# LSTM over 512 steps with residual, input projection by fast block multiplication

A Trainium2 kernel in Tile, and a series of changes to it. Each change is traced through the code, then its result is given.

The kernel runs a 512-step LSTM recurrence whose input projection is computed ahead of the steps in superblocks of 32 steps, each by 26 block products that are split again into seven TensorE products. Step `k` works on window `v = k + 4`: VectorE forms the operand sums and combines the results, ScalarE moves partial results between PSUM and SBUF, and finished rows go to DRAM through `store`. `fill_bias` writes the bias into an `xw` tile, `load_xw` accumulates the stored projection onto it, and `seed_first` and `seed_last` copy it into the `gates` banks, where the `h_part` matmuls add the recurrent term. Deferred vector work waits in `due` with a deadline window, and the Python lists `free` and `node_free` hand out its SBUF buffers. The first 48 steps are projected outside the superblocks, and the last 16 directly by `tail_products`; semaphores generated from the recorded tile accesses order the engines and the DMAs.

## The inputs

The reference program's inputs, by name, type and shape:

~~~text
x: float32 [32, 512, 512]
cond_1024: float32 [32, 512]
L0_cond_Wx: float32 [512, 2048]
L0_cond_Wh: float32 [512, 2048]
L0_cond_b: float32 [2048]
~~~

## The kernel

This version passes the check below.

~~~python
from bisect import insort
from contextlib import ExitStack
from itertools import count as count_from
import concourse.bass as bass
import concourse.tile as tile
from concourse import mybir
from concourse._compat import with_exitstack
F32 = mybir.dt.float32
AF = mybir.ActivationFunctionType
PSUM = bass.MemoryType.PSUM
DRAM = bass.MemoryType.DRAM
P = 128
B = 32
T = 512
NJ = 4
G = 4
IFG = 3 * P
ROW = 8
NROWS = T // ROW
C = 256
MO = 4
A_OPS = [('add', 2, 3), ('add', 1, 8), ('add', 0, 9), ('add', 6, 7), ('sub', 11, 0), ('sub', 6, 4), ('sub', 13, 2), ('sub', 12, 1), ('add', 1, 3), ('add', 13, 16), ('add', 5, 8), ('add', 3, 5), ('add', 4, 18), ('sub', 6, 0), ('sub', 4, 11), ('add', 5, 22), ('add', 19, 21), ('sub', 7, 19)]
A_OF = [0, 8, 0, 1, 9, 10, 11, 1, 12, 14, 15, 17, 16, 5, 13, 18, 2, 19, 20, 4, 21, 22, 23, 24, 25, 7]
B_OF = [[(2, 1), (3, 1)], [(6, 1)], [(3, 1), (0, -1)], [(4, 1), (6, 1)], [(0, 1), (6, 1)], [(0, 1)], [(1, 1), (3, 1)], [(7, 1), (4, -1)], [(5, 1), (7, 1), (1, -1), (3, -1), (4, -1), (6, -1)], [(3, 1), (0, -1)], [(4, 1), (6, 1), (5, -1), (7, -1)], [(0, 1), (7, -1)], [(4, 1), (0, -1)], [(5, 1)], [(3, 1), (7, -1)], [(2, 1), (1, -1), (6, -1)], [(2, 1), (6, -1)], [(1, 1), (6, 1), (2, -1), (5, -1)], [(2, 1), (1, -1)], [(1, 1)], [(0, 1), (2, 1), (5, 1), (7, 1), (1, -1), (3, -1), (4, -1), (6, -1)], [(1, 1), (3, 1), (7, -1)], [(7, 1)], [(1, 1), (4, 1), (6, 1), (2, -1), (5, -1), (7, -1)], [(4, 1), (7, -1)], [(5, 1), (7, 1), (1, -1), (3, -1)]]
C_OPS = [('sub', 4, 1), ('sub', 26, 3), ('sub', 26, 5), ('sub', 2, 28), ('sub', 3, 28), ('sub', 0, 29), ('add', 7, 29), ('sub', 6, 32), ('add', 3, 32), ('add', 33, 8), ('sub', 8, 0), ('sub', 9, 27), ('add', 35, 10), ('add', 7, 11), ('add', 37, 39), ('add', 27, 12), ('add', 39, 12), ('sub', 14, 40), ('add', 13, 15), ('add', 1, 15), ('sub', 16, 44), ('add', 1, 16), ('sub', 46, 17), ('sub', 45, 18), ('add', 13, 19), ('sub', 19, 49), ('sub', 20, 2), ('sub', 52, 42), ('sub', 21, 19), ('add', 6, 54), ('add', 14, 55), ('add', 14, 54), ('add', 53, 22), ('add', 55, 22), ('sub', 23, 17), ('add', 56, 60), ('add', 58, 61), ('add', 24, 61), ('add', 52, 63), ('add', 36, 63), ('sub', 25, 57), ('sub', 25, 65)]
C_OF = [30, 38, 31, 34, 41, 48, 47, 43, 62, 50, 51, 59, 64, 66, 67, 56]
R = len(A_OF)
PER = ROW * MO
HEAD = 6 * ROW
TAIL = 2 * ROW
NSB = (T - HEAD - TAIL) // PER
END = HEAD + NSB * PER
assert END + TAIL == T
LEAD = 28
NODES = 10
FIXED = 160
ROOM = 4300
FIRST_SUMS = 1200
BETWEEN = 1300
HEAD_ROOM = 5000
HALF_ROOM = 1500
COPIED = (23, 24, 25)
SLACK = [3, 3, 5, 8]
AHEAD = 5
def rows_by_use():
    found = []
    def visit(v):
        if v < 2 * MO:
            found.append(v // 2)
        else:
            visit(A_OPS[v - 2 * MO][1])
            visit(A_OPS[v - 2 * MO][2])
    for v in A_OF:
        visit(v)
    return list(dict.fromkeys(found))
ROWS_AT = rows_by_use()
UNITS = [(i, j) for i in range(1, HEAD // ROW) for j in range(NJ)]
RESIDENT = (0, 1, 5)
B_AT = [B_OF.index(b) for b in B_OF]
B_OPS = [
    (0, "add", 2, 3),
    -1,
    (2, "sub", 3, 0),
    -3,
    (3, "add", 4, 6),
    -4,
    (4, "add", 0, 6),
    -5,
    (6, "add", 1, 3),
    -7,
    (11, "sub", 0, 7),
    -12,
    (12, "sub", 4, 0),
    -13,
    (16, "sub", 2, 6),
    -17,
    (15, "sub", 24, 1),
    -16,
    (7, "sub", 7, 4),
    -8,
    (18, "sub", 2, 1),
    -19,
    (10, "sub", 6, 15),
    (10, "sub", 18, 5),
    -11,
    (23, "sub", 18, 26),
    -24,
    (24, "sub", 4, 7),
    -25,
    (17, "sub", 31, 32),
    -18,
    (14, "sub", 3, 7),
    -15,
    (21, "add", 22, 1),
    -22,
    (25, "sub", 5, 29),
    -26,
    (8, "sub", 33, 4),
    (8, "sub", 16, 6),
    -9,
    (20, "add", 16, 0),
    (20, "add", 28, 2),
    -21,
]
def check_sums():
    value = {b: {b: 1} for b in range(8)}
    for op in B_OPS:
        if isinstance(op, int):
            continue
        n, how, a, b = op
        total = dict(value[a])
        for block, sign in value[b].items():
            total[block] = total.get(block, 0) + (sign if how == "add" else -sign)
        value[8 + n] = {block: sign for block, sign in total.items() if sign}
    for n, terms in enumerate(B_OF):
        assert len(terms) == 1 or value[8 + B_AT[n]] == dict(terms)
check_sums()
def windows_of(k):
    return [k + 4]
START = windows_of(HEAD - LEAD)[0]
UNIT_AT = [u if u < NJ else NJ + (u - NJ) * (START - NJ - 1) // (len(UNITS) - NJ - 1) for u in range(len(UNITS))]
assert len(set(UNIT_AT)) == len(UNITS) and max(UNIT_AT) < START
def begin(n):
    half, at = divmod(n, R // 2)
    return PER // 2 * half + at + (at >= 5) + (at >= 9)
def streamed(n):
    return len(B_OF[n]) > 1 or B_OF[n][0][0] not in RESIDENT
LAST = START + PER * (NSB - 1) + begin(R - 1)
HALVES = LAST + 3 - 4
class Job:
    pass
@with_exitstack
def kernel_body(
    ctx: ExitStack,
    tc: tile.TileContext,
    x: bass.AP,
    h0: bass.AP,
    wx: bass.AP,
    wh: bass.AP,
    bias: bass.AP,
    out: bass.AP,
):
    nc = tc.nc
    const = ctx.enter_context(tc.tile_pool(name="const", bufs=1))
    xpool = ctx.enter_context(tc.tile_pool(name="xpool", bufs=7))
    spool = ctx.enter_context(tc.tile_pool(name="spool", bufs=4))
    rpool = ctx.enter_context(tc.tile_pool(name="rpool", bufs=1))
    upool = ctx.enter_context(tc.tile_pool(name="upool", bufs=1))
    opool = ctx.enter_context(tc.tile_pool(name="opool", bufs=2))
    work = ctx.enter_context(tc.tile_pool(name="work", bufs=1))
    dram = ctx.enter_context(tc.tile_pool(name="dram", bufs=1, space=DRAM))
    psum = ctx.enter_context(tc.tile_pool(name="psum", bufs=1, space=PSUM))
    gates = [psum.tile([P, G * P], F32, name=f"gates_{i}") for i in range(2)]
    accs = [psum.tile([P, 2, C], F32, name=f"acc_{i}") for i in range(2)]
    p5 = psum.tile([P, 2, C], F32, name="p5")
    pps = [psum.tile([P, 2, C], F32, name=f"pp_{i}") for i in range(3)]
    bias_t = const.tile([P, G * NJ], F32, name="bias_t")
    bias_sb = const.tile([P, G * P], F32, name="bias_sb")
    h_init = const.tile([P, NJ, B], F32, name="h_init")
    wh_sb = const.tile([P, NJ, NJ, 2 * C], F32, name="wh_sb")
    raw_sb = const.tile([P, 8, 4, C], F32, name="raw_sb")
    raw = [raw_sb[:, i] for i in range(8)]
    tt_ = [const.tile([P, 4, C], F32, name=f"t_{i}") for i in range(8)]
    rows, xw, stored = {}, {}, {}
    def load_row(i, a=0, b=ROW):
        if i not in rows:
            rows[i] = xpool.tile([P, ROW, NJ, B], F32, name=f"row_{i}", tag="row")
        nc.sync.dma_start(
            out=rows[i][:, a:b].rearrange("p t q b -> p (t q b)"),
            in_=x[i][:, a * P : b * P],
        )
    xr = {}
    def load_residual(t):
        m = xr[t] = xr[t + 1] = opool.tile([P, 2, NJ, B], F32, name=f"xr_{t}", tag="xr")
        i, a = divmod(t, ROW)
        nc.sync.dma_start(
            out=m.rearrange("p t q b -> p (t q b)"),
            in_=x[i][:, a * P : (a + 2) * P],
        )
    def load_raw(q):
        k, e = divmod(q, 2)
        nc.sync.dma_start(
            out=raw_sb[:, NJ * k : NJ * k + NJ, 2 * e : 2 * e + 2].rearrange("p j n c -> p j (n c)"),
            in_=wx[NJ * k : NJ * k + NJ, :, 2 * e * C : (2 * e + 2) * C].rearrange("j p c -> p j c"),
        )
    nc.scalar.dma_start(out=bias_t, in_=bias)
    c_init = work.tile([P, P], F32, name="c_init", tag="c", bufs=2)
    nc.vector.memset(c_init, 0.0)
    load_row(0, 0, 4)
    for q in range(4):
        load_raw(q)
    load_row(0, 4, 8)
    load_row(1)
    nc.sync.dma_start(out=h_init.rearrange("p q b -> p (q b)"), in_=h0)
    for k in range(NJ):
        nc.sync.dma_start(out=wh_sb[:, k].rearrange("p j c -> p (j c)"), in_=wh[:, k])
    load_residual(0)
    load_row(2)
    def t_sums(i):
        w, t = raw[i], tt_[i]
        return [
            lambda: nc.vector.tensor_sub(t[:, 0::3], w[:, 1::2], w[:, 0:2]),
            lambda: nc.vector.tensor_sub(t[:, 1], w[:, 3], t[:, 0]),
            lambda: nc.vector.tensor_sub(t[:, 2], w[:, 2], t[:, 1]),
        ]
    def raw_factor(i, s):
        return raw[i][:, {1: 0, 2: 2, 3: 3}[s]] if s in (1, 2, 3) else tt_[i][:, {4: 2, 5: 0, 6: 1, 7: 3}[s]]
    PLACE = {1: (0, 0), 5: (0, 1), 6: (0, 2), 4: (1, 0), 7: (1, 1), 2: (1, 2), 3: (1, 3)}
    kept = {
        n: (
            dram.tile([P, 3 * C], F32, name=f"keep_a_{n}"),
            dram.tile([P, 4 * C], F32, name=f"keep_b_{n}"),
        )
        for n in range(R)
        if streamed(n) and B_AT[n] == n
    }
    def keep(n, blocks, differences):
        a, b = (t.rearrange("p (n c) -> p n c", c=C) for t in kept[n])
        for to, part in (
            (a[:, 0:1], blocks[0]),
            (a[:, 1:3], differences[:, 0:2]),
            (b[:, 0:2], differences[:, 2:4]),
            (b[:, 2:4], blocks[1]),
        ):
            nc.sync.dma_start(out=to, in_=part)
    def ring(n, name):
        return (
            rpool.tile([P, 3, C], F32, name=f"wa_{name}", tag="wa", bufs=3),
            rpool.tile([P, 4, C], F32, name=f"wb_{name}", tag="wb", bufs=4),
        )
    def push_factors():
        v = nc.vector
        made, ops, done = {}, [], []
        def outer(n, how, a, b, part):
            if n not in made:
                made[n] = ring(n, f"make_{n}")
            def source(u):
                if part == 2:
                    return tt_[u] if u < 8 else made[u - 8][1]
                if u < 8:
                    return raw[u][:, 0:1] if part == 0 else raw[u][:, 2:4]
                return made[u - 8][0][:, 0:1] if part == 0 else made[u - 8][0][:, 1:3]
            (v.tensor_add if how == "add" else v.tensor_sub)(source(8 + n), source(a), source(b))
        for n in range(R):
            if streamed(n) and len(B_OF[n]) == 1:
                i = B_OF[n][0][0]
                ops.append((0, lambda n=n, i=i: keep(n, (raw[i][:, 0:1], raw[i][:, 2:4]), tt_[i])))
        for op in B_OPS:
            if isinstance(op, int):
                n = -1 - op
                ops.append((0, lambda n=n: keep(n, (made[n][0][:, 0:1], made[n][0][:, 1:3]), made[n][1])))
            else:
                for part, columns in ((0, C), (1, 2 * C), (2, 4 * C)):
                    ops.append((columns, lambda op=op, part=part: outer(*op, part)))
        for i, (columns, fn) in enumerate(ops):
            def go(fn=fn):
                fn()
                done.append(fn)
            push(2 + (START - 6) * i // len(ops), columns, go, lambda _, i=i: len(done) == i)
    def inner_sums(a, s):
        v = nc.vector
        return [s[:, g] for g in range(4)], [
            lambda: v.tensor_add(s[:, 0], a(1, 0), a(1, 1)),
            lambda: v.tensor_sub(s[:, 1], s[:, 0], a(0, 0)),
            lambda: v.tensor_sub(s[:, 2], a(0, 0), a(1, 0)),
            lambda: v.tensor_sub(s[:, 3], a(0, 1), s[:, 1]),
        ]
    def block(src):
        return lambda g, e: src[:, 4 * g : 4 * g + 4, e]
    def raw_block(i, k):
        return rows[i][:, :, 2 * k : 2 * k + 2]
    due, order = [], count_from(0)
    def push(window, columns, fn, ready):
        insort(due, (window, next(order), columns, fn, ready))
    def run_due(v, room):
        i = spent = 0
        while i < len(due):
            window, _, columns, fn, ready = due[i]
            if window > v and (columns + FIXED > room - spent or not ready(v)):
                i += 1
                continue
            assert ready(window)
            due.pop(i)
            fn()
            spent += columns + FIXED
            i = 0
        return spent
    nodes, node_uses = {}, {}
    node_pairs = [const.tile([P, 2, ROW, 2, B], F32, name=f"nodes_{i}") for i in range(NODES // 2)]
    node_free = [pair[:, e] for pair in node_pairs[:3] for e in range(2)]
    def node(sb, v):
        if v < 2 * MO:
            return raw_block(HEAD // ROW + MO * sb + v // 2, v % 2)
        return nodes[sb, v]
    def node_done(sb, v):
        if v < 2 * MO:
            return
        node_uses[sb, v] -= 1
        if node_uses[sb, v] == 0:
            node_free.append(nodes.pop((sb, v)))
    NODE_USES = [A_OF.count(v) for v in range(2 * MO + len(A_OPS))]
    for _, a, b in A_OPS:
        NODE_USES[a] += 1
        NODE_USES[b] += 1
    def push_sums(job, sb, n):
        def want(v):
            if v < 2 * MO or (sb, v) in node_uses:
                return
            how, a, b = A_OPS[v - 2 * MO]
            want(a)
            want(b)
            node_uses[sb, v] = NODE_USES[v]
            def make():
                dst = nodes[sb, v] = node_free.pop(0)
                fn = nc.vector.tensor_add if how == "add" else nc.vector.tensor_sub
                fn(dst, node(sb, a), node(sb, b))
                node_done(sb, a)
                node_done(sb, b)
            push(
                job.w,
                4 * P,
                make,
                lambda _: len(node_free) > 0 and all(u < 2 * MO or (sb, u) in nodes for u in (a, b)),
            )
        want(A_OF[n])
        s = job.sums = [None] * 4
        def push_sum(i, fn):
            def go():
                s[i] = spool.tile([P, 4, B], F32, name=f"s{i}_{sb}_{n}", tag=f"s{i}", bufs=(4, 6, 4, 4)[i])
                fn(nc.vector, block(node(sb, A_OF[n])))
            push(
                job.w + i,
                P,
                go,
                lambda v: v + 1 >= job.w + i
                and (A_OF[n] < 2 * MO or (sb, A_OF[n]) in nodes)
                and (i % 2 == 0 or s[i // 2] is not None),
            )
        push_sum(0, lambda v, a: v.tensor_add(s[0], a(1, 0), a(1, 1)))
        push_sum(1, lambda v, a: v.tensor_sub(s[1], s[0], a(0, 0)))
        push_sum(2, lambda v, a: v.tensor_sub(s[2], a(0, 0), a(1, 0)))
        push_sum(3, lambda v, a: v.tensor_sub(s[3], a(0, 1), s[1]))
    def left(a, s, sums):
        if s in (1, 2, 4):
            return a(*{1: (0, 0), 2: (0, 1), 4: (1, 1)}[s])
        return sums[{5: 0, 6: 1, 7: 2, 3: 3}[s]]
    jobs = {}
    count = 0
    def new_job(w, late5=False):
        nonlocal count
        job = Job()
        job.w, job.w5 = w, w + late5
        job.acc = accs[w % 2][:, w // 2 % 2]
        job.pp = pps[2 * count % 3], pps[(2 * count + 1) % 3]
        count += 1
        jobs[w] = job
        return job
    def product(job, s):
        dst = {
            1: job.acc,
            6: job.acc,
            7: job.acc,
            5: p5[:, 0],
            2: job.pp[0][:, 0],
            3: job.pp[0][:, 1],
            4: job.pp[1][:, 0],
        }[s]
        for m, (a, w) in enumerate(job.factors(s)):
            for t in range(4):
                nc.tensor.matmul(
                    dst[t * B : (t + 1) * B],
                    a[:, t],
                    w,
                    start=s in (1, 5) and m == 0,
                    stop=True,
                    skip_group_check=True,
                )
    def products(v):
        for late, ss in ((4, (4,)), (2, (7,)), (0, (1,)), (1, (6,)), (0, (5,)), (1, (5,)), (3, (2, 3))):
            job = jobs.get(v - late)
            for s in ss if job else ():
                if s != 5 or job.w5 == v:
                    product(job, s)
                if s == 4:
                    job.release()
    def evacuate(v, room):
        taken = run_due(v - 0.5, FIRST_SUMS)
        for half, late in ((1, 5), (0, 4)):
            job = jobs.get(v - late)
            if job:
                taken += job.finish(half)
        job = jobs.get(v - 1)
        if job:
            job.pu = upool.tile([P, 2, C], F32, name=f"pu_{job.w}", tag="pu", bufs=4)
            nc.scalar.copy(job.pu[:, 0], job.acc)
        for job in (jobs.get(v - 1), jobs.get(v - 2)):
            if job and job.w5 == v - 1:
                job.p5 = upool.tile([P, C], F32, name=f"p5_{job.w}", tag="p5", bufs=4)
                nc.scalar.copy(job.p5, p5[:, 0])
        job = jobs.get(v - 2)
        if job:
            nc.vector.tensor_add(job.pu[:, 1], job.acc, job.p5)
            taken += C + FIXED
        job = jobs.get(v - 3)
        if job:
            taken += run_due(v, min(room - taken, BETWEEN))
            nc.scalar.copy(job.pp[0], job.pu)
            nc.scalar.copy(job.pp[1][:, 0], job.acc)
            nc.vector.tensor_add(job.pp[1][:, 1], job.acc, job.p5)
            taken += C + FIXED
        return taken
    spare = [const.tile([P, 2, 2 * C], F32, name="slot")]
    free = []
    unit_free = spare + [pair.rearrange("p m t e b -> p m (t e b)") for pair in node_pairs[3:]]
    others = [t for i in range(8) if i not in RESIDENT for t in (raw[i], tt_[i])]
    def head_done():
        free.extend(t.rearrange("p (h n) c -> p h (n c)", h=2) for t in others)
        free.extend(spare)
        free.extend(spool.tile([P, 2, 2 * C], F32, name=f"slot_h{i}", tag="sums", bufs=2) for i in range(2))
        node_free.extend(pair[:, e] for pair in node_pairs[3:] for e in range(2))
    def store(i, j, f):
        if i not in stored:
            stored[i] = dram.tile([ROW, P, 2 * C], F32, name=f"xw_{i}", tag="xw", bufs=8)
        to = stored[i].rearrange("(g t) p c -> t p g c", g=2)
        for t in range(4):
            nc.sync.dma_start(out=to[t, j * B : (j + 1) * B], in_=f[t * B : (t + 1) * B])
    def finish_unit(job, i, j):
        def finish(half):
            if half == 0:
                job.f = unit_free.pop(0)
            nc.scalar.copy(job.f[:, half], job.pp[half].rearrange("p n c -> p (n c)"))
            if half:
                store(i, j, job.f)
                unit_free.append(job.f)
            return 0
        return finish
    ready = list(range(R))
    for _, a, b in C_OPS:
        ready.append(max(ready[a], ready[b]))
    by_ready = {n: [R + i for i in range(len(C_OPS)) if ready[R + i] == n] for n in range(R)}
    uses = [0] * len(ready)
    copied = set()
    for i, (_, a, b) in enumerate(C_OPS):
        n = ready[R + i]
        uses[a] += 1
        uses[b] += 1
        for v, other in ((a, b), (b, a)):
            if v < R and (v != n or other == v or n in COPIED):
                copied.add(v)
    for v in C_OF:
        uses[v] += 1
        if v < R:
            copied.add(v)
    users = {v: [R + i for i, (_, a, b) in enumerate(C_OPS) if v in (a, b)] for v in range(len(ready))}
    at_half = set()
    for v in range(len(ready) - 1, R - 1, -1):
        n = ready[v]
        if (n in C_OPS[v - R][1:] and n not in COPIED) or any(ready[u] == n and (u in at_half) for u in users[v]):
            at_half.add(v)
    def done_at(n):
        return begin(n) + 4
    limit = {}
    for v in range(len(ready) - 1, R - 1, -1):
        n = ready[v]
        limit[v] = min(
            [limit[u] if u not in at_half else done_at(ready[u]) for u in users[v]]
            + [done_at(n) + 1 + SLACK[at // NJ] for at, u in enumerate(C_OF) if u == v]
        )
        if v not in at_half and limit[v] < done_at(n) + 2:
            at_half.add(v)
    sums, left_uses, moved = {}, {}, set()
    def last_use(sb, v):
        return [u for u in (C_OPS[v - R][1:] if v >= R else ()) if left_uses.get((sb, u)) == 1 and u not in C_OF]
    def slot(sb, v):
        ends = last_use(sb, v)
        if ends:
            sums[sb, v] = sums[sb, ends[0]]
            moved.add((sb, ends[0]))
        else:
            sums[sb, v] = free.pop(0)
        left_uses[sb, v] = uses[v]
    def used(sb, v):
        if (sb, v) in left_uses:
            left_uses[sb, v] -= 1
            if left_uses[sb, v] == 0:
                f = sums.pop((sb, v))
                if (sb, v) not in moved:
                    free.append(f)
    def put_out(sb, v):
        for at, u in enumerate(C_OF):
            if u == v:
                i, j = divmod(at, NJ)
                store(HEAD // ROW + MO * sb + i, j, sums[sb, v])
                used(sb, v)
    def add(v):
        return nc.vector.tensor_add if C_OPS[v - R][0] == "add" else nc.vector.tensor_sub
    def finish_product(job, sb, n):
        def finish(half):
            pp = job.pp[half].rearrange("p n c -> p (n c)")
            if n in copied:
                if half == 0:
                    slot(sb, n)
                nc.scalar.copy(sums[sb, n][:, half], pp)
            def source(v):
                return pp if v == n else sums[sb, v][:, half]
            taken = 0
            for v in by_ready[n]:
                _, a, b = C_OPS[v - R]
                if v in at_half:
                    if half == 0:
                        slot(sb, v)
                    add(v)(sums[sb, v][:, half], source(a), source(b))
                    taken += 4 * P + FIXED
                    if half == 1:
                        for u in (a, b):
                            if u != n or n in copied:
                                used(sb, u)
            if half == 0:
                return taken
            for v in by_ready[n]:
                if v in at_half:
                    put_out(sb, v)
                    continue
                def go(v=v):
                    _, a, b = C_OPS[v - R]
                    slot(sb, v)
                    add(v)(sums[sb, v], sums[sb, a], sums[sb, b])
                    used(sb, a)
                    used(sb, b)
                    put_out(sb, v)
                push(
                    START + PER * sb + limit[v] - 0.5,
                    8 * P,
                    go,
                    lambda at, v=v: all((sb, u) in sums for u in C_OPS[v - R][1:])
                    and (last_use(sb, v) or len(free) > (at < START + PER * sb + limit[v] - 0.5)),
                )
            return taken
        return finish
    def flat(bank):
        return bank if len(bank.shape) == 2 else bank.rearrange("p n c -> p (n c)")
    def direct(t, bank, qs=range(4), cols=slice(0, 512)):
        i, a = divmod(t, ROW)
        for q in qs:
            k, e = divmod(q, 2)
            for j in range(NJ):
                nc.tensor.matmul(
                    flat(bank)[j * B : (j + 1) * B, cols],
                    rows[i][:, a, q],
                    raw[NJ * k + j][:, 2 * e : 2 * e + 2].rearrange("p n c -> p (n c)")[:, cols],
                    start=q == 0,
                    stop=True,
                    skip_group_check=True,
                )
    def keep_direct(t, bank, room=None):
        if room is not None:
            xw[t] = room
        elif t < 4:
            xw[t] = upool.tile([P, G * P], F32, name=f"xw_{t}", tag="xw", bufs=4)
        else:
            xw[t] = node_free[t - 4].rearrange("p t e b -> p (t e b)")
        nc.vector.tensor_add(xw[t], flat(bank), bias_sb)
    pieces = [(t, q, e) for t in range(END, T) for q in range(NJ) for e in ((slice(0, 512),) if q == 0 else (slice(0, C), slice(C, 512)))]
    whole, tail_columns = [], [0]
    tail_banks = [p5, accs[1 - LAST % 2], accs[LAST % 2], *pps]
    def tail_room():
        if not node_free:
            f = free.pop(0)
            node_free.extend(f[:, e].rearrange("p (t e b) -> p t e b", t=ROW, e=2) for e in range(2))
        return node_free.pop(0).rearrange("p t e b -> p (t e b)")
    def tail_products(v):
        if v < LAST + 3:
            return
        for t in whole:
            keep_direct(t, tail_banks[(t - END) % 6], tail_room())
        whole.clear()
        columns = 512 * NJ * (v - LAST - 2) * TAIL // (T - 1 - LAST)
        while pieces and tail_columns[0] < columns:
            t, q, cols = pieces.pop(0)
            direct(t, tail_banks[(t - END) % 6], (q,), cols)
            tail_columns[0] += cols.stop - cols.start
            if q == NJ - 1 and cols.stop == 512:
                whole.append(t)
    def fill_bias(t):
        xw[t] = upool.tile([P, G * P], F32, name=f"xw_{t}", tag="xw", bufs=4)
        nc.sync.dma_start(out=xw[t], in_=bias_sb)
    def load_xw(t):
        i, a = divmod(t, ROW)
        nc.gpsimd.dma_start(out=xw[t], in_=stored[i][a], accum_op=mybir.AluOpType.add)
    halves = gates[HALVES % 2], gates[(HALVES + 1) % 2]
    HP = P // 2
    def half(a, m):
        return a.rearrange("p (g u) -> p g u", u=P)[:, :, m * HP : (m + 1) * HP]
    def bank_half(m):
        return halves[m][:, 0 : G * HP].rearrange("p (g u) -> p g u", u=HP)
    def seed_half(t, m):
        if t < T:
            nc.scalar.copy(bank_half(m), half(xw[t], m))
    def seed_first(t):
        if t == HALVES:
            seed_half(t, 0)
        elif t < HALVES:
            nc.scalar.copy(gates[t % 2][:, 0:IFG], xw[t][:, 0:IFG])
    def seed_last(t):
        if t == HALVES:
            seed_half(t, 1)
        elif t < HALVES:
            nc.scalar.copy(gates[(t + 1) % 2][:, IFG:], xw[t][:, IFG:])
    state = {"c": c_init, "ht": h_init}
    ig = work.tile([P, P], F32, name="ig")
    def h_part(t):
        for g, cols in ((gates[t % 2], slice(0, IFG)), (gates[(t + 1) % 2], slice(IFG, G * P))):
            for k in range(NJ):
                for j in range(NJ):
                    nc.tensor.matmul(
                        g[j * B : (j + 1) * B, cols],
                        state["ht"][:, k, :],
                        wh_sb[:, k, j, cols],
                        start=False,
                        stop=True,
                        skip_group_check=True,
                    )
    def h_halves(t):
        for ks in ((0, 1), (2, 3)):
            for m in range(2):
                for k in ks:
                    for j in range(NJ):
                        nc.tensor.matmul(
                            bank_half(m)[j * B : (j + 1) * B],
                            state["ht"][:, k, :],
                            half(wh_sb[:, k, j], m),
                            start=False,
                            stop=True,
                            skip_group_check=True,
                        )
    def x_last():
        state["x"] = work.tile([P, P], F32, name="x_last")
        nc.vector.transpose(state["x"], xr[T - 1][:, 1].rearrange("p q b -> p (q b)"))
    def cell(t):
        n, tt = divmod(t, ROW)
        s = work.tile([P, G, P], F32, name=f"s_{t}", tag="s")
        fc = work.tile([P, P], F32, name=f"fc_{t}", tag="fc")
        c = work.tile([P, P], F32, name=f"c_{t}", tag="c", bufs=2)
        tc_t, h = ig, fc
        ht = work.tile([P, NJ, B], F32, name=f"ht_{t}", tag="ht", bufs=3)
        g = gates[t % 2].rearrange("p (g u) -> p g u", u=P)
        o = gates[(t + 1) % 2].rearrange("p (g u) -> p g u", u=P)[:, 3]
        nc.scalar.activation(s[:, 0:2], g[:, 0:2], AF.Sigmoid)
        nc.scalar.activation(s[:, 2], g[:, 2], AF.Tanh)
        nc.scalar.activation(s[:, 3], o, AF.Sigmoid)
        nc.vector.tensor_mul(fc, s[:, 1], state["c"])
        nc.vector.tensor_mul(ig, s[:, 0], s[:, 2])
        nc.vector.tensor_add(c, fc, ig)
        nc.scalar.activation(tc_t, c, AF.Tanh)
        nc.vector.tensor_mul(h, s[:, 3], tc_t)
        nc.vector.transpose(ht.rearrange("p q b -> p (q b)"), h)
        state["c"], state["ht"] = c, ht
        put_step(t)
    def cell_halves(t):
        n, tt = divmod(t, ROW)
        s = work.tile([P, G, P], F32, name=f"s_{t}", tag="s")
        fc = work.tile([P, P], F32, name=f"fc_{t}", tag="fc")
        c = work.tile([P, P], F32, name=f"c_{t}", tag="c", bufs=2)
        ht = work.tile([P, NJ, B], F32, name=f"ht_{t}", tag="ht", bufs=3) if t < T - 1 else None
        us = [slice(m * HP, (m + 1) * HP) for m in range(2)]
        def gates_of(m):
            g, u = bank_half(m), us[m]
            nc.scalar.activation(s[:, 0:2, u], g[:, 0:2], AF.Sigmoid)
            nc.scalar.activation(s[:, 2, u], g[:, 2], AF.Tanh)
            nc.scalar.activation(s[:, 3, u], g[:, 3], AF.Sigmoid)
        def sums_of(m):
            u = us[m]
            nc.vector.tensor_mul(fc[:, u], s[:, 1, u], state["c"][:, u])
            nc.vector.tensor_mul(ig[:, u], s[:, 0, u], s[:, 2, u])
            nc.vector.tensor_add(c[:, u], fc[:, u], ig[:, u])
        def end_of(m):
            u = us[m]
            nc.vector.tensor_mul(fc[:, u], s[:, 3, u], ig[:, u])
            if t == T - 1:
                nc.vector.tensor_add(ig[:, u], fc[:, u], state["x"][:, u])
            else:
                nc.vector.transpose(ht[:, 2 * m : 2 * m + 2].rearrange("p q b -> p (q b)"), fc[:, u])
        gates_of(0)
        seed_half(t + 1, 0)
        sums_of(0)
        nc.scalar.activation(ig[:, us[0]], c[:, us[0]], AF.Tanh)
        end_of(0)
        gates_of(1)
        seed_half(t + 1, 1)
        sums_of(1)
        nc.scalar.activation(ig[:, us[1]], c[:, us[1]], AF.Tanh)
        end_of(1)
        if t == T - 1:
            nc.sync.dma_start(out=out[n][:, tt * P : (tt + 1) * P], in_=ig)
            return
        state["c"], state["ht"] = c, ht
        put_step(t)
    def put_step(t):
        n, tt = divmod(t, ROW)
        ht = state["ht"]
        if tt % 2 == 0:
            state["oc"] = opool.tile([P, 2, NJ, B], F32, name=f"oc_{t}", tag="oc")
        (nc.gpsimd if t < T - 3 else nc.vector).tensor_add(state["oc"][:, tt % 2], xr[t][:, tt % 2], ht)
        if tt % 2 == 1 or t == T - 2:
            m = tt % 2 + 1
            nc.sync.dma_start(
                out=out[n][:, (tt + 1 - m) * P : (tt + 1) * P],
                in_=state["oc"][:, 0:m].rearrange("p t q b -> p (t q b)"),
            )
    for u, (i, j) in zip(UNIT_AT, UNITS):
        job = new_job(u)
        job.kind = (i, j)
    for sb in range(NSB):
        for n in range(R):
            job = new_job(START + PER * sb + begin(n), n % (R // 2) in (4, 8, 12))
            job.kind = (sb, n)
    head_sums = {}
    def prepare(v):
        job = jobs.get(v)
        ops = []
        if job is None or job.w >= START:
            return ops
        i, j = job.kind
        for k in range(2):
            if (i, k) not in head_sums:
                if (i, 0) not in head_sums:
                    both = spool.tile([P, 2, 4, 4, B], F32, name=f"s_h{i}", tag="sums", bufs=2)
                head_sums[i, k], more = inner_sums(block(raw_block(i, k)), both[:, k])
                ops += more
        job.factors = lambda s: [
            (left(block(raw_block(i, k)), s, head_sums[i, k]), raw_factor(NJ * k + j, s)) for k in range(2)
        ]
        job.finish = finish_unit(job, i, j)
        job.release = lambda: None
        return ops
    later = [w for w in sorted(jobs) if w >= START]
    def announce(v):
        while later and later[0] <= v + AHEAD:
            job = jobs[later.pop(0)]
            describe(job, *job.kind)
    def describe(job, sb, n):
        if not streamed(n):
            right = lambda s: raw_factor(B_OF[n][0][0], s)
        else:
            right = lambda s: job.ring[PLACE[s][0]][:, PLACE[s][1]]
        job.factors = lambda q: [(left(block(node(sb, A_OF[n])), q, job.sums), right(q))]
        job.finish = finish_product(job, sb, n)
        job.release = lambda: node_done(sb, A_OF[n])
        push_sums(job, sb, n)
    again = [i for i in range(8) if i not in RESIDENT][1::2]
    def fetch(v):
        job = jobs.get(v + 2)
        if job and job.w >= START and streamed(job.kind[1]):
            job.ring = [rpool.tile([P, 3, C], F32, name=f"wa_{job.w}", tag="wa", bufs=3), None]
            nc.sync.dma_start(out=job.ring[0].rearrange("p n c -> p (n c)"), in_=kept[B_AT[job.kind[1]]][0])
        job = jobs.get(v)
        if job and job.w >= START and streamed(job.kind[1]):
            job.ring[1] = rpool.tile([P, 4, C], F32, name=f"wb_{job.w}", tag="wb", bufs=4)
            nc.sync.dma_start(out=job.ring[1].rearrange("p n c -> p (n c)"), in_=kept[B_AT[job.kind[1]]][1])
        if v in (LAST - 4, LAST - 2):
            load_row(END // ROW + (v - LAST + 4) // 2)
        for i in [i for i in range(8) if i not in RESIDENT][2 * (v - LAST) - 2 : 2 * (v - LAST)] if v > LAST else ():
            if i in again:
                f = free.pop(0)
                raw[i] = f.rearrange("p h (n c) -> p (h n) c", c=C)
            else:
                raw[i] = rpool.tile([P, 4, C], F32, name=f"raw_again_{i}", tag="wb", bufs=4)
            nc.sync.dma_start(out=raw[i].rearrange("p n c -> p (n c)"), in_=wx[i])
        sb, rest = divmod(v + 8 - START, PER)
        if v + 6 in UNIT_AT[2 * NJ :: NJ]:
            load_row(3 + UNIT_AT[2 * NJ :: NJ].index(v + 6))
        if rest < MO and 0 <= sb < NSB:
            load_row(HEAD // ROW + MO * sb + ROWS_AT[rest])
    with tc.manual_schedule():
        warm = work.tile([P, G, P], F32, name="warm", tag="s")
        nc.scalar.activation(warm[:, 0], c_init, AF.Sigmoid)
        for m in range(3 * NJ):
            nc.tensor.matmul(
                pps[2][m % NJ * B : (m % NJ + 1) * B].rearrange("p n c -> p (n c)"),
                c_init[:, 0:B],
                c_init.unsqueeze(1).to_broadcast([P, 4, P]),
                start=True,
                stop=True,
            )
        nc.vector.transpose(
            bias_sb.rearrange("p (m l) -> p m l", l=B),
            bias_t.unsqueeze(2).to_broadcast([P, G * NJ, B]),
        )
        firsts = [gates[0], gates[1], pps[0], pps[1]]
        for q in range(4):
            for t in range(4):
                direct(t, firsts[t], (q,))
        for i in range(6):
            for op in t_sums(i):
                op()
        for op in prepare(0):
            op()
        products(0)
        for t in range(4):
            keep_direct(t, firsts[t])
        for i in range(6, 8):
            for op in t_sums(i):
                op()
        push_factors()
        for v, t in enumerate(range(4, ROW), 1):
            direct(t, gates[t % 2])
            for op in prepare(v):
                op()
            if v < 4:
                evacuate(v, 0)
            run_due(0, 2400)
            keep_direct(t, gates[t % 2])
            if v < 4:
                products(v)
                fetch(v)
        seed_first(0)
        seed_last(0)
        seed_first(1)
        for k in range(T):
            if k % 2 == 0 and k + 2 < T:
                load_residual(k + 2)
            if 2 * 4 - 4 <= k and k + 4 < END:
                fill_bias(k + 4)
            if 2 * 4 - 3 <= k and k + 3 < END:
                load_xw(k + 3)
            (h_part if k < HALVES else h_halves)(k)
            for m, v in enumerate(windows_of(k)):
                if v == START + 4:
                    assert len(due) == 0 or due[0][0] >= START
                    head_done()
                announce(v)
                room = HEAD_ROOM if v < START - 4 else ROOM if k < HALVES - 1 else HALF_ROOM
                run_due(v, room - evacuate(v, room))
                products(v)
                tail_products(v)
                fetch(v)
                if k == T - 2:
                    x_last()
                if m == 0:
                    (cell if k < HALVES else cell_halves)(k)
                    seed_first(k + 2)
                    seed_last(k + 1)
                for op in prepare(v + 1):
                    op()
        assert not due
_INS = ["x", "cond_1024", "L0_cond_Wx", "L0_cond_Wh", "L0_cond_b"]
def _laid_out(name, a):
    import numpy as _np
    if name == "x":
        a = a.reshape(B, NROWS, ROW, NJ, NJ, B).transpose(1, 3, 5, 2, 4, 0).reshape(NROWS, P, ROW * P)
    elif name == "cond_1024":
        a = a.reshape(B, NJ, NJ, B).transpose(1, 3, 2, 0).reshape(P, P)
    elif name == "L0_cond_Wx":
        a = a.reshape(NJ, 2, 2, B, G, NJ, P)[:, :, :, :, [0, 1, 3, 2]]
        a = a.transpose(1, 5, 0, 3, 2, 4, 6).reshape(8, P, 4 * C)
    elif name == "L0_cond_Wh":
        a = a.reshape(NJ, NJ, B, G, NJ, P)[:, :, :, [0, 1, 3, 2]]
        a = a.transpose(0, 2, 1, 4, 3, 5).reshape(P, NJ, NJ * 2 * C)
    else:
        a = a.reshape(G, NJ, P)[[0, 1, 3, 2]]
        a = a.transpose(1, 0, 2).reshape(NJ, G * NJ, B).transpose(0, 2, 1).reshape(P, G * NJ)
    return _np.ascontiguousarray(a)
def kernel(**inputs):
    import numpy as _np
    import concourse.bacc as _bacc
    import concourse.tile as _tile
    from concourse import mybir as _mybir
    from concourse.bass_utils import run_bass_kernel_spmd as _run
    nc = _bacc.Bacc("TRN2", target_bir_lowering=False, num_devices=1, dynamic_dma_scratch_size=1024)
    arrays, args = {}, []
    for name in _INS:
        a = _laid_out(name, _np.asarray(inputs[name]))
        arrays[f"in_{name}_dram"] = a
        args.append(nc.dram_tensor(f"in_{name}_dram", a.shape, _mybir.dt.from_np(a.dtype), kind="ExternalInput").ap())
    args.append(nc.dram_tensor("out_0_dram", (NROWS, P, ROW * P), F32, kind="ExternalOutput").ap())
    with _tile.TileContext(nc) as tc:
        kernel_body(tc, *args)
    r = _run(nc, [arrays], core_ids=[0])
    got = r.results[0]["out_0_dram"]
    got = got.reshape(NROWS, NJ, B, ROW, NJ, B).transpose(5, 0, 3, 1, 4, 2).reshape(B, T, NJ * P)
    got = _np.ascontiguousarray(got)
    last = r.results[0]["out_0_dram"][-1, :, (ROW - 1) * P :]
    got[:, -1] = last.reshape(NJ, B, NJ * B).transpose(1, 0, 2).reshape(B, NJ * P)
    return got
~~~

## The check

Each version is built for the chip and then run in the instruction-level simulator with its race detector on. The run must end, and the outputs must be finite and agree with the reference within bounds. A version can fail by a data race (a PSUM bank conflict among them), a semaphore race, a deadlock, NaN or inf, wrong values, a read of memory that it has not written, or a refusal by the build. The simulator fills memory that was never written with NaN and refuses most reads of bytes that still belong to an earlier tile. Tile gives a tile its slot at its first write; tiles of one tag take their slots in the order in which the code first writes them, while other ready work may be reordered; a deadlock over slots is found when the kernel is built.

## Change 1, to the kernel above

~~~diff
--- before.py
+++ after.py
@@ -539,15 +539,15 @@
         return finish
     def flat(bank):
         return bank if len(bank.shape) == 2 else bank.rearrange("p n c -> p (n c)")
-    def direct(t, bank, qs=range(4), cols=slice(0, 512)):
+    def direct(t, bank, qs=range(4)):
         i, a = divmod(t, ROW)
         for q in qs:
             k, e = divmod(q, 2)
             for j in range(NJ):
                 nc.tensor.matmul(
-                    flat(bank)[j * B : (j + 1) * B, cols],
+                    flat(bank)[j * B : (j + 1) * B],
                     rows[i][:, a, q],
-                    raw[NJ * k + j][:, 2 * e : 2 * e + 2].rearrange("p n c -> p (n c)")[:, cols],
+                    raw[NJ * k + j][:, 2 * e : 2 * e + 2].rearrange("p n c -> p (n c)"),
                     start=q == 0,
                     stop=True,
                     skip_group_check=True,
@@ -560,8 +560,8 @@
         else:
             xw[t] = node_free[t - 4].rearrange("p t e b -> p (t e b)")
         nc.vector.tensor_add(xw[t], flat(bank), bias_sb)
-    pieces = [(t, q, e) for t in range(END, T) for q in range(NJ) for e in ((slice(0, 512),) if q == 0 else (slice(0, C), slice(C, 512)))]
-    whole, tail_columns = [], [0]
+    pieces = [(t, q) for t in range(END, T) for q in range(NJ)]
+    whole = []
     tail_banks = [p5, accs[1 - LAST % 2], accs[LAST % 2], *pps]
     def tail_room():
         if not node_free:
@@ -574,19 +574,18 @@
         for t in whole:
             keep_direct(t, tail_banks[(t - END) % 6], tail_room())
         whole.clear()
-        columns = 512 * NJ * (v - LAST - 2) * TAIL // (T - 1 - LAST)
-        while pieces and tail_columns[0] < columns:
-            t, q, cols = pieces.pop(0)
-            direct(t, tail_banks[(t - END) % 6], (q,), cols)
-            tail_columns[0] += cols.stop - cols.start
-            if q == NJ - 1 and cols.stop == 512:
+        room = 1 if v <= LAST + 3 else 2
+        for t, q in pieces[:room]:
+            direct(t, tail_banks[(t - END) % 6], (q,))
+            if q == NJ - 1:
                 whole.append(t)
-    def fill_bias(t):
+        del pieces[:room]
+    def load_xw(t):
         xw[t] = upool.tile([P, G * P], F32, name=f"xw_{t}", tag="xw", bufs=4)
-        nc.sync.dma_start(out=xw[t], in_=bias_sb)
-    def load_xw(t):
         i, a = divmod(t, ROW)
-        nc.gpsimd.dma_start(out=xw[t], in_=stored[i][a], accum_op=mybir.AluOpType.add)
+        nc.sync.dma_start(out=xw[t], in_=stored[i][a])
+    def add_bias(t):
+        nc.gpsimd.tensor_add(xw[t], xw[t], bias_sb)
     halves = gates[HALVES % 2], gates[(HALVES + 1) % 2]
     HP = P // 2
     def half(a, m):
@@ -819,17 +818,17 @@
         for k in range(T):
             if k % 2 == 0 and k + 2 < T:
                 load_residual(k + 2)
-            if 2 * 4 - 4 <= k and k + 4 < END:
-                fill_bias(k + 4)
             if 2 * 4 - 3 <= k and k + 3 < END:
                 load_xw(k + 3)
             (h_part if k < HALVES else h_halves)(k)
+            if 2 * 4 - 2 <= k and k + 2 < END:
+                add_bias(k + 2)
             for m, v in enumerate(windows_of(k)):
                 if v == START + 4:
                     assert len(due) == 0 or due[0][0] >= START
                     head_done()
                 announce(v)
-                room = HEAD_ROOM if v < START - 4 else ROOM if k < HALVES - 1 else HALF_ROOM
+                room = ROOM if v >= START - 4 else HEAD_ROOM
                 run_due(v, room - evacuate(v, room))
                 products(v)
                 tail_products(v)
~~~

The change loads `xw` by plain DMA and adds the bias on GpSimd two steps ahead, issues tail products in whole pieces and uses `ROOM` to the end. Two things are to be checked: whether the tail's faster use of `free` and `node_free` leaves enough slots for the remaining sums, and whether every tile from `load_xw` receives `bias_sb` exactly once before `seed_first` reads it.

`tail_products` issues one piece at `v` = 473 and two in each later window, so `t = 496 + d` is complete at `475 + 2d` and `tail_room` is called at `476 + 2d`. The last job starts at `LAST` = 470 and is released at 474, so all ten node buffers are in `node_free` for `d` = 0 to 9. The other six tiles take three entries of `free`, at 496, 500 and 504. `head_done` puts 13 buffers there, and `raw[3]` and `raw[6]` keep two. The largest `limit` is 34 + 1 + 8 = 43, so every sum of the last superblock is issued by window 440 + 43 - 0.5 = 482.5. `ROOM` lets a sum go earlier, but its `ready` test then asks that it inherit a buffer or that `len(free)` exceed 1. Eleven buffers are then free, and the tail takes none from a sum.

`load_xw(k + 3)` runs for `k` = 5 to 492 and `add_bias(k + 2)` for `k` = 6 to 493: both cover `t` = 8 to 495 once. The add is written before `seed_first(k + 2)`, so the tracked accesses order DMA, add and copy. All other tiles get `bias_sb` in `keep_direct` only.

Verdict: it passes the check.

Result: the version passed the check.

## Change 2, on top of change 1

~~~diff
--- before.py
+++ after.py
@@ -38,7 +38,6 @@
 FIRST_SUMS = 1200
 BETWEEN = 1300
 HEAD_ROOM = 5000
-HALF_ROOM = 1500
 COPIED = (23, 24, 25)
 SLACK = [3, 3, 5, 8]
 AHEAD = 5
@@ -580,12 +579,12 @@
             if q == NJ - 1:
                 whole.append(t)
         del pieces[:room]
+    def fill_bias(t):
+        xw[t] = upool.tile([P, G * P], F32, name=f"xw_{t}", tag="xw", bufs=4)
+        nc.sync.dma_start(out=xw[t], in_=bias_sb)
     def load_xw(t):
-        xw[t] = upool.tile([P, G * P], F32, name=f"xw_{t}", tag="xw", bufs=4)
         i, a = divmod(t, ROW)
-        nc.sync.dma_start(out=xw[t], in_=stored[i][a])
-    def add_bias(t):
-        nc.gpsimd.tensor_add(xw[t], xw[t], bias_sb)
+        nc.gpsimd.dma_start(out=xw[t], in_=stored[i][a], accum_op=mybir.AluOpType.add)
     halves = gates[HALVES % 2], gates[(HALVES + 1) % 2]
     HP = P // 2
     def half(a, m):
@@ -818,11 +817,11 @@
         for k in range(T):
             if k % 2 == 0 and k + 2 < T:
                 load_residual(k + 2)
+            if 2 * 4 - 5 <= k and k + 5 < END:
+                fill_bias(k + 5)
             if 2 * 4 - 3 <= k and k + 3 < END:
                 load_xw(k + 3)
             (h_part if k < HALVES else h_halves)(k)
-            if 2 * 4 - 2 <= k and k + 2 < END:
-                add_bias(k + 2)
             for m, v in enumerate(windows_of(k)):
                 if v == START + 4:
                     assert len(due) == 0 or due[0][0] >= START
~~~

The change restores the bias prefill and accumulating load in place of `add_bias`, issues the prefill five steps ahead and deletes `HALF_ROOM`. Two things are to be checked: whether `load_xw` accumulates only after the prefill of the same tile has landed, and whether four `xw` slots suffice when `fill_bias(k + 5)` is issued before `seed_last(k + 1)`.

`fill_bias(t)` is called in step `t - 5` and `load_xw(t)` in step `t - 3`, each once for `t` = 8 to 495. The first is an `nc.sync` copy of `bias_sb`, the second an `nc.gpsimd` transfer with `accum_op`, and both write `xw[t]`. The Trainium skill's page "DMA: Bandwidth & Descriptors" says an accumulate reads its destination and writes it later, and that only the earlier transfer's completion semaphore orders the two. The recorded write to the same tile makes the accumulate wait for exactly that completion.

Tag `xw` is written in the order 0 to 3, then 8, 9 and so on. From `k` = 7, the write of `xw[k + 5]` therefore takes the slot of `xw[k + 1]`, whose last read, `seed_last(k + 1)` or from `k` = 469 `seed_half(k + 1, 1)` in `cell_halves(k)`, comes later in step `k`. The slot is taken at the first write, so this copy of the bias is held until that read. That read needs `xw[k + 1]`, filled in step `k - 4` and accumulated in step `k - 2`, and the gate activations of step `k`. Neither uses `xw[k + 5]`, so likely no circle closes through that tile.

Verdict: it passes the check.

Result: the version passed the check.

## Change 3, on top of change 2

~~~diff
--- before.py
+++ after.py
@@ -555,7 +555,7 @@
         if room is not None:
             xw[t] = room
         elif t < 4:
-            xw[t] = upool.tile([P, G * P], F32, name=f"xw_{t}", tag="xw", bufs=4)
+            xw[t] = upool.tile([P, G * P], F32, name=f"xw_{t}", tag="xw", bufs=6)
         else:
             xw[t] = node_free[t - 4].rearrange("p t e b -> p (t e b)")
         nc.vector.tensor_add(xw[t], flat(bank), bias_sb)
@@ -580,7 +580,7 @@
                 whole.append(t)
         del pieces[:room]
     def fill_bias(t):
-        xw[t] = upool.tile([P, G * P], F32, name=f"xw_{t}", tag="xw", bufs=4)
+        xw[t] = upool.tile([P, G * P], F32, name=f"xw_{t}", tag="xw", bufs=6)
         nc.sync.dma_start(out=xw[t], in_=bias_sb)
     def load_xw(t):
         i, a = divmod(t, ROW)
~~~

The change raises the `xw` buffer count from four to six in both `keep_direct` and `fill_bias`. Two things are to be checked: whether six slots let `fill_bias(k + 5)` take a tile whose previous holder's last `seed_last` read is already issued, and whether the two extra `[P, G * P]` buffers in `upool` fit in SBUF beside the other pools.

Tag `xw` is written in the order 0 to 3, then 8, 9 and so on. With six slots, `fill_bias(k + 5)` takes over the slot of the tile six writes earlier, which is `xw[k - 1]` once `k` reaches 9. Its last read, `seed_last(k - 1)` or from `k` = 471 `seed_half(k - 1, 1)`, is issued in step `k - 2`. Both requests now say six, so the tag is consistent and the slot order holds.

Per partition, `const` takes 122.5625 KiB: `wh_sb`, `raw_sb` and the eight `t_` tiles 32 each, the node pairs 20, `slot` 4, `bias_sb` 2, `h_init` 0.5 and `bias_t` 64 bytes. `xpool` takes 28, `spool` 9 + 8 = 17, `rpool` 9 + 16 = 25 and `opool` 4. `upool` takes 8 for `pu`, 4 for `p5` and 6 x 2 = 12 for `xw`, 24 in all. These six pools need 220.5625 KiB. The Trainium skill's page "SBUF — State Buffer" gives 224 KiB active, so under 3.5 KiB remain, even before any DMA scratch. `work`, the last SBUF pool, needs 6: `s` 2, `ht` 1.5, `c` 1, and `ig`, `fc` and `x_last` 0.5 each. It cannot be placed.

Verdict: the build refuses it.

Result: the version was refused by the build.

~~~text
ValueError: Not enough space for pool "work" with 6 kb per partition, max_allocated=0 in MemoryType.SB. There was 2.28125 kb per partition left
  Pool allocated at kernel.py:149
  line 875, in kernel: kernel_body(tc, *args)
~~~

## Change 4, to the kernel above

~~~diff
--- before.py
+++ after.py
@@ -829,7 +829,7 @@
                     assert len(due) == 0 or due[0][0] >= START
                     head_done()
                 announce(v)
-                room = HEAD_ROOM if v < START - 4 else ROOM if k < HALVES - 1 else HALF_ROOM
+                room = ROOM if v >= START - 4 else HEAD_ROOM
                 run_due(v, room - evacuate(v, room))
                 products(v)
                 tail_products(v)
~~~

The change applies `ROOM` instead of `HALF_ROOM` to the deferred vector work in the steps from `HALVES - 1` on. Two things are to be checked: whether sums that `run_due` now issues earlier have their sources ready and a slot in `free`, and whether `tail_room` and the reloads into `raw` still find buffers no longer needed by pending sums.

The larger room applies from `k = HALVES - 1` = 468, window 472, when only the last superblock, based at 440, has sums left. `run_due` issues such a sum early only if its `ready(v)` holds: both operands in `sums`, and either `last_use` names a source or `len(free)` exceeds 1. More room cannot bypass that test. The sums that become ready from 473 on inherit a buffer: 60 from 23, 61 from 60, 62 from 58, 63 from 24, 64 from 52, 65 from 36, 66 from 57, 67 from 25.

`head_done` supplies 13 buffers. At `fetch(472)` `raw[3]` holds one and sums at most eight: 14, 17, 23, 36, 52, 54, 55 and 58, with 56 and 57 replacing 55 and 54. At least four are left, for `raw[6]` and then for the copies of 24 at 473 and 25 at 474. Sums 50 and 51 are in `at_half`, so `finish` put them out by 468 and the buffers of 13 and 49 are already back. All sums are issued by 482.5. `tail_room` uses the ten node buffers, back at 474, for `t` = 496 to 505 and first pops `free` at 501, when eleven are there.

Verdict: it passes the check.

Result: the version passed the check.
